# A change to a kernel

A Trainium2 kernel in raw Bass. Each change is traced through the code before it is run; then its result is given, and at the end why.

## The inputs

The reference program's inputs, by name, type and shape:

~~~text
L0_attn_x: float32 [8, 512, 128]
L0_attn_wq: float32 [128, 128]
L0_attn_bq: float32 [128]
L0_attn_wk: float32 [128, 128]
L0_attn_bk: float32 [128]
L0_attn_wv: float32 [128, 128]
L0_attn_bv: float32 [128]
L0_attn_wc: float32 [128, 128]
L0_attn_bc: float32 [128]
L0_ffn_router_w: float32 [8, 128]
L0_ffn_router_b: float32 [8]
L0_ffn_experts_inter: float32 [7, 128, 512]
L0_ffn_experts_out: float32 [7, 512, 128]
L1_attn_Wq: float32 [128, 128]
L1_attn_bq: float32 [128]
L1_attn_Wk: float32 [128, 128]
L1_attn_bk: float32 [128]
L1_attn_Wv: float32 [128, 128]
L1_attn_bv: float32 [128]
L1_attn_Wo: float32 [128, 128]
L1_attn_bo: float32 [128]
L1_ffn_signatures_raw: float32 [64, 128]
L1_ffn_knot_values: float32 [8]
L1_ffn_temperature: float32 [1]
L1_ffn_compress_w1: float32 [128, 32]
L1_ffn_compress_b1: float32 [32]
L1_ffn_compress_w2: float32 [32, 2]
L1_ffn_compress_b2: float32 [2]
L1_ffn_spline_w1: float32 [64, 2, 16]
L1_ffn_spline_b1: float32 [64, 16]
L1_ffn_spline_w2: float32 [64, 16, 1]
L1_ffn_spline_b2: float32 [64, 1]
L1_ffn_directions: float32 [64, 128]
L1_ffn_norm_gamma: float32 [128]
L1_ffn_norm_beta: float32 [128]
L1_ffn_output_scale: float32 [1]
L2_attn_Wq: float32 [128, 1024]
L2_attn_Wk: float32 [128, 1024]
L2_attn_Wv: float32 [128, 1024]
L2_attn_Wo: float32 [1024, 128]
L2_attn_bo: float32 [128]
L2_ffn_W: float32 [32, 128, 128]
L2_ffn_b: float32 [32, 128]
L2_ffn_ids: int32 [8]
L2_ffn_weights: float32 [8]
L3_attn_Wq: float32 [128, 128]
L3_attn_bq: float32 [128]
L3_attn_Wk: float32 [128, 128]
L3_attn_bk: float32 [128]
L3_attn_Wv: float32 [128, 128]
L3_attn_bv: float32 [128]
L3_ffn_gate_w: float32 [8, 128]
L3_ffn_w_up: float32 [8, 128, 512]
L3_ffn_w_down: float32 [8, 512, 128]
~~~

## The kernel

This version passes the check below. Parts that the changes do not touch are left out, as marked.

~~~python
from collections import namedtuple
from contextlib import ExitStack
import numpy as np
import concourse.bass as bass
import concourse.mybir as mybir
F32 = mybir.dt.float32
BF16 = mybir.dt.bfloat16
I32 = mybir.dt.int32
ALU = mybir.AluOpType
ACT = mybir.ActivationFunctionType
AX = mybir.AxisListType
P = 128
D = 128
B, L = 8, 512
TB = L // P
NT = B * TB
BT = 4
# ... lines 18 to 28 left out
    def free(self, ins):
        ins.then_inc(self.sem, 1)
        self.n += 1
# ... lines 32 to 35 left out
def semaphores(nc, names):
    for n in names.split():
        if n not in ALL_SEMS.made:
            ALL_SEMS.made[n] = ALL_SEMS.ctx.enter_context(nc.semaphore(n))
    return namedtuple("Semaphores", names)(*[ALL_SEMS.made[n] for n in names.split()])
# ... lines 41 to 46 left out
    def __init__(self, nc, ctx, G, s, tag, psum=None, n=1):
        sb = lambda name, shape, dt=F32: ctx.enter_context(nc.sbuf_tensor(f"{tag}_{name}", shape, dt))
        self.nc, self.G, self.s = nc, G, s
        self.n, self.tiles = n, n * TB
        self.xb = sb("xb", [P, self.tiles, D])
# ... lines 52 to 55 left out
        self.xn = sb("xn", [P, self.tiles, D])
# ... lines 57 to 69 left out
    def tile_statistics(self, dve, do, src, k=0):
        for t in range(k * TB, k * TB + TB):
            do.free(dve.bn_stats(self.stats[:, t, :], src[:, t, :]))
    def aggregate(self, dve, do, k=0):
# ... lines 74 to 79 left out
    def scale(self, dve, turn, src, dst, k=0):
        dve.wait_ge(self.s.rstd_ready, turn)
        for t in range(k * TB, k * TB + TB):
            dve.tensor_scalar(dst[:, t, :], src[:, t, :], self.mv[:, t, 0:1], self.rstd[:, t:t + 1],
                              ALU.subtract, ALU.mult).then_inc(self.s.xn_ready, 1)
# ... lines 85 to 105 left out
    sb = lambda n, shape, dt=F32: ctx.enter_context(nc.sbuf_tensor(n, shape, dt))
    G = Shared()
    G.x, G.minus_half = sb("x", [P, NT + TB, D]), sb("minus_half", [P, TB])
    G.ident, G.ident16 = sb("ident", [P, P]), sb("ident16", [P, P], BF16)
    G.WcT, G.bcomb = sb("WcT", [D, D]), sb("bcomb", [P, D])
    G.M, G.gateT = sb("M", [D, KINDS, D]), sb("gateT", [D, KINDS])
    G.route = sb("route", [D, KINDS + NCT + COMP_H])
    G.table = sb("table", [NCT, T_ALL])
    G.knots, G.inv_temp, G.out_scale = sb("knots", [P, KINDS]), sb("inv_temp", [P, 1]), sb("out_scale", [P, 1])
    G.cb1, G.cw2, G.cb2 = sb("cb1", [P, COMP_H]), sb("cw2", [P, 2, COMP_H]), sb("cb2", [P, 2])
    G.half_gamma, G.half_beta, G.desc = sb("half_gamma", [P, D]), sb("half_beta", [P, D]), sb("desc", [P, KINDS])
# ... lines 117 to 136 left out
            def _(act):
                load_linear(act)
                load_spline(act)
                load_segment(act)
                act.wait_ge(linear.gate_loaded, 16)
                act.wait_ge(segment.seg_loaded, 128)
# ... lines 143 to 158 left out
            def _(pe):
                pe.wait_ge(s.made, 1)
                turn_adapters(pe)
                multiply_linear(pe)
            @block.vector
            def _(dve):
                combine_adapters(dve)
                make_signatures(dve)
                copy_linear(dve)
# ... lines 168 to 174 left out
            def _(sp):
                for q in range(4):
                    sp.dma_start(out.rearrange("b (t p) d -> p (b t) d", p=P)[
                        :, q * NT // 4:(q + 1) * NT // 4, :],
                        G.x[:, q * NT // 4:(q + 1) * NT // 4, :]).then_inc(s.stored, 16)
                sp.wait_ge(s.stored, 64)
# ... lines 181 to 199 left out
        do = Chain(dve, s.sum_chain)
# ... lines 201 to 217 left out
        N = Norm(nc, ctx, G, s, tag, n=NB)
# ... lines 219 to 235 left out
                def _(pool):
                    N.gpsimd(pool)
                @block.scalar
                def _(act):
                    N.scalar(act)
# ... lines 241 to 270 left out
    E, I = up.shape[0], up.shape[1]
# ... lines 272 to 295 left out
    G.before = ctx.enter_context(nc.sbuf_tensor("before", [P, KINDS, KINDS], F32))
# ... lines 297 to 300 left out
        pool.affine_select(out=G.before[:], in_=G.before[:], compare_op=ALU.is_gt, fill=0.0, base=0,
                           pattern=[[1, KINDS], [-1, KINDS]], channel_multiplier=0
                           ).then_inc(s.before_made, 1)
# ... lines 304 to 309 left out
        sb = lambda n, shape, dt=F32: ctx.enter_context(nc.sbuf_tensor(f"{tag}_{n}", shape, dt))
# ... lines 311 to 313 left out
        N = Norm(nc, ctx, G, s, tag, [psT[:]], n=NB)
# ... lines 315 to 361 left out
                def _(pool):
                    N.gpsimd(pool)
                @block.scalar
                def _(act):
                    N.scalar(act)
                    act.wait_ge(s.shifted, 1)
                    act.activation(probs[:], probs[:], ACT.Exp).then_inc(s.exp_ready, 1)
# ... lines 369 to 386 left out
    sb = lambda n, shape, dt=F32: ctx.enter_context(nc.sbuf_tensor(n, shape, dt))
    G.routerT, G.router_b = sb("routerT", [D, KINDS]), sb("router_b", [P, KINDS])
    G.upto, G.ones = sb("upto", [P, P]), sb("ones", [P, P])
    G.batch_no = sb("batch_no", [P, NT])
# ... lines 391 to 397 left out
        pool.affine_select(out=G.upto[:], in_=G.ones[:], compare_op=ALU.is_ge, fill=0.0, base=0,
                           pattern=[[1, P]], channel_multiplier=-1).then_inc(s.upto_made, 1)
# ... lines 400 to 405 left out
    I = inp["L0_ffn_experts_inter"].shape[2]
# ... lines 407 to 409 left out
        sb = lambda n, shape, dt=F32: ctx.enter_context(nc.sbuf_tensor(f"{tag}_{n}", shape, dt))
# ... lines 411 to 454 left out
                    def _(pool):
                        N.gpsimd(pool)
                    @block.scalar
                    def _(act):
                        N.scalar(act)
                        act.wait_ge(s.xnT_ready, NB)
                        act.activation(xnT_all[:, bass.ds(b * (NB * L), NB * L)], N.xnT[:], ACT.Copy).then_inc(s.a_chain, 1)
                        act.wait_ge(s.shifted, 1)
                        act.activation(probs[:], probs[:], ACT.Exp).then_inc(s.exp_ready, 1)
# ... lines 464 to 546 left out
                    def _(sp):
                        for e in range(E):
                            sp.dma_start(weight[:, e, :], rows_dram[e, bass.ds(b * L, L)].partition_broadcast(P)
                                         ).then_inc(s.weights_here, 16)
                        sp.wait_ge(s.weights_here, 16 * E)
                    @block.scalar
                    def _(act):
                        act.activation(xm[:], xnT_all[:, bass.ds(b * L, L)], ACT.Copy).then_inc(s.x_here, 1)
                        act.wait_ge(s.hidden_used, E * C)
                        act.activation(sumT[:], sumT_ps[:], ACT.Copy).then_inc(s.sumT_ready, 1)
# ... lines 557 to 596 left out
    sb = lambda n, shape, dt=F32: ctx.enter_context(nc.sbuf_tensor(n, shape, dt))
    G.seg_w = {n: sb(f"seg_{n}", [D, D]) for n in ("wq", "wk", "wv", "wc")}
    G.seg_bq, G.seg_bk = sb("seg_bq", [D, 1]), sb("seg_bk", [D, 1])
    G.seg_bv, G.seg_bc = sb("seg_bv", [P, D]), sb("seg_bc", [P, D])
    G.seg_P = sb("seg_P", [P, SB, TB, P])
# ... lines 602 to 613 left out
def segment_attention(nc, G, tag):
    SEG = 32
    NS = L // SEG
    ST = P // SEG
    SCALE = float(np.float32(1.0) / np.sqrt(np.float32(8)))
    with ExitStack() as ctx:
        sb = lambda n, shape, dt=F32: ctx.enter_context(nc.sbuf_tensor(f"{tag}_{n}", shape, dt))
        pb = lambda n: [ctx.enter_context(nc.psum_tensor(f"{tag}_ps_{n}{j}", [P, 512], F32)) for j in range(SB)]
# ... lines 622 to 624 left out
        N = Norm(nc, ctx, G, s, tag, [x[:] for x in k_ps], n=SB)
# ... lines 626 to 628 left out
        pT = sb("pT", [P, SB, TB, SEG])
# ... lines 630 to 634 left out
        with nc.Fori(0, B // SB) as b:
            with nc.Block() as block:
                @block.vector
                def _(dve):
# ... lines 639 to 666 left out
                    for j in batches:
# ... lines 668 to 672 left out
                        for i in range(ST):
                            rows = slice(i * SEG, (i + 1) * SEG)
# ... lines 675 to 701 left out
                def _(pool):
                    N.gpsimd(pool)
# ... lines 704 to 766 left out
T_ALL = T_DIR + D
def spline_prepare(nc, own, G, inp):
# ... lines 769 to 787 left out
    def make(pool):
        pool.iota(G.desc[:], pattern=[[-1, KINDS]], base=KINDS, channel_multiplier=0,
                  allow_small_or_imprecise_dtypes=True).then_inc(s.desc_made, 1)
        pool.wait_ge(s.desc_made, 1)
    def signatures(dve):
        do = Chain(dve, s.sp_chain)
# ... lines 794 to 813 left out
def spline_ffn(nc, G, tag):
    NR = KINDS + NCT + COMP_H
    with ExitStack() as ctx:
        sb = lambda n, shape, dt=F32: ctx.enter_context(nc.sbuf_tensor(f"{tag}_{n}", shape, dt))
# ... lines 818 to 828 left out
                    def _(dve):
                        do = Chain(dve, s.v_chain)
                        N.vector(dve, do, b)
                        dve.wait_ge(s.xn_ready, WT)
                        do(dve.tensor_copy(xn_all[:, tiles, :], N.xn[:]))
                    @block.gpsimd
                    def _(pool):
                        N.gpsimd(pool)
                    @block.scalar
                    def _(act):
                        N.scalar(act)
                        for k in range(NB):
                            act.wait_ge(s.route_psum, k + 1)
                            act.activation(route[:, bass.ds(b * WT + k * TB, TB), :], r_ps[k % 2][:, :, 0:NR], ACT.Copy
                                           ).then_inc(s.a_chain, 1)
# ... lines 844 to 856 left out
        with ExitStack() as own:
            so = lambda n, shape, dt=F32: own.enter_context(nc.sbuf_tensor(f"{tag}_{n}", shape, dt))
# ... lines 859 to 928 left out
        with ExitStack() as own:
            so = lambda n, shape, dt=F32: own.enter_context(nc.sbuf_tensor(f"{tag}_{n}", shape, dt))
# ... lines 931 to 935 left out
            rows, xnb, cb = so("rows", [P, WT, T_ALL]), so("xnb", [P, WT, D]), so("cb", [P, WT, 2])
# ... lines 937 to 967 left out
                    def _(pool):
                        N.gpsimd(pool)
# ... lines 970 to 999 left out
H, W8 = 16, 8
LANE = 64
SHIFT = 6 * W8
PRODUCTS = (("h", "h"), ("h", "m"), ("m", "h"), ("h", "l"), ("l", "h"), ("m", "m"))
def narrow_prepare(nc, ctx, G, inp, k):
    sb = lambda n, shape, dt=F32: ctx.enter_context(nc.sbuf_tensor(f"n{k}_{n}", shape, dt))
    R = f"L{k}_attn_"
    G.nw = sb("w", [D, 3 * D])
    G.nb = sb("b", [P, 3 * D])
# ... lines 1009 to 1011 left out
        G.nwo, G.nbo = sb("wo", [D, D]), sb("bo", [P, D])
        G.rope = sb("rope", [P, 2, TB, W8 // 2])
        loads += [(G.nwo[:], inp[R + "Wo"]), (G.nbo[:], row_layout(inp[R + "bo"])), (G.rope[:], inp["rope"])]
    G.lanes = [sb(f"lanes{i}", [P, TB, 2 * H, LANE], BF16) for i in range(2)]
    G.v_pad = [sb(f"v_pad{i}", [P, TB, H, 32]) for i in range(2)]
# ... lines 1017 to 1020 left out
            def _(sp):
                for to, of in loads:
                    sp.dma_start(to, of).then_inc(s.nw_loaded, 16)
                sp.wait_ge(s.nw_loaded, 16 * len(loads))
            @block.gpsimd
            def _(pool):
                do = Chain(pool, s.lanes_cleared)
                do.free(pool.memset(G.v_pad[0][:], 0.0))
                do(pool.memset(G.v_pad[1][:], 0.0))
                for i in range(2):
                    do(pool.memset(G.v_pad[i][:, :, :, W8], 1.0))
            @block.vector
            def _(dve):
                do = Chain(dve, s.lanes_set)
                do.free(dve.memset(G.lanes[0][:], 0.0))
                do(dve.memset(G.lanes[1][:], 0.0))
                for i in range(2):
                    do(dve.memset(G.lanes[i][:, :, H:, SHIFT:SHIFT + 3], 1.0))
        clear(nc, s)
def narrow_attention(nc, G, k, tag):
    once = k == 1
    QH = 4
    LAG = 2
    PLAG = 2
    HEADS = BT * H
    PAIRS = HEADS // 2
    SCALE = float(np.float32(1.0) / np.sqrt(np.float32(W8)))
    UNITS = HEADS * TB
    NA = 2 if once else 3
    BY_DVE = 3
    NP = 4
    NL, NF = 3, 3
    with ExitStack() as ctx:
        sb = lambda n, shape, dt=F32: ctx.enter_context(nc.sbuf_tensor(f"{tag}_{n}", shape, dt))
        pb = lambda n, shape, dt=F32: ctx.enter_context(nc.psum_tensor(f"{tag}_ps_{n}", shape, dt))
# ... lines 1056 to 1060 left out
        sa = [pb(f"a{i}", [P, 512]) for i in range(NA)]
        st = [pb(f"t{i}", [P, 512]) for i in range(2)]
        lanesT_ps = pb("lanesT", [P, 2, L], BF16)
        shifted_ps = pb("shiftedT", [P, 2, L], BF16) if once else None
        o_ps, ot_ps = pb("o", [P, L]), pb("ot", [P, TB, P])
        ot_flat = ot_ps[:].rearrange("p t k -> p (t k)")
        N = Norm(nc, ctx, G, s, tag, [ot_flat])
# ... lines 1068 to 1071 left out
        neg_max = sb("neg_max", [P, UNITS])
        pT = sb("pT", [P, NP, L])
# ... lines 1074 to 1080 left out
        rows = [x[:].rearrange("p t h c -> p (t h) c") for x in G.lanes]
# ... lines 1082 to 1086 left out
        def norm_T(pe, j):
# ... lines 1088 to 1150 left out
        def copy_v(pool, do, j, buf):
            pool.wait_ge(s.qkv_added, TB * (j + 1))
            if j:
                pool.wait_ge(s.pv_done, TB * H * j)
            do(pool.tensor_copy(G.v_pad[buf][:, :, :, 0:W8], qkv[:, :, 2 * H:, :]))
            pool.engine_nop().then_inc(s.v_ready, 1)
# ... lines 1157 to 1165 left out
        def copy_xnT(act, j):
            act.wait_ge(s.xnT_psum, j + 1)
            if j:
                act.wait_ge(s.qkv_psum, TB * j)
            act.activation(N.xnT[:], ot_flat, ACT.Copy).then_inc(s.xnT_ready, 1)
        with nc.Block() as block:
            @block.tensor
            def _(pe):
                norm_T(pe, 0)
                for t in range(TB):
                    qkv_product(pe, 0, t, True)
# ... lines 1177 to 1189 left out
            def _(pool):
                do = Chain(pool, s.p_chain)
                reciprocal_std(pool, 0)
                copy_v(pool, do, 0, 0)
                copy_high(pool, do, 0, 0, 0)
                copy_high(pool, do, 0, 0, 1)
            @block.scalar
            def _(act):
                copy_xnT(act, 0)
        clear(nc, s)
        with nc.Fori(0, B // BT) as b:
            tiles_of = lambda j: bass.ds(b * (BT * TB) + j * TB, TB)
            with nc.Block() as block:
                @block.tensor
                def _(pe):
                    def lanes_T(g):
                        if g:
                            pe.wait_ge(s.lanesT_ready, g)
                        j, pair = divmod(g, H // 2)
# ... lines 1209 to 1220 left out
                    def scores(n):
# ... lines 1222 to 1238 left out
                    def by_keys(n):
                        h, kt = divmod(n, TB)
# ... lines 1241 to 1254 left out
                    def product(n):
                        h, kt = divmod(n, TB)
# ... lines 1257 to 1261 left out
                        at = 32 * (h % QH)
# ... lines 1263 to 1281 left out
                    def output(j):
# ... lines 1283 to 1327 left out
                def _(dve):
# ... lines 1329 to 1336 left out
                    def maximum(n):
                        dve.wait_ge(s.score_psum, n + 1)
                        dve.tensor_reduce(neg_max[:, n:n + 1], sa[n % NA][:], AX.X, ALU.max, negate=True
                                          ).then_inc(s.max_ready, 1)
# ... lines 1341 to 1348 left out
                    def divide(q):
# ... lines 1350 to 1353 left out
                        at = q % (H // QH) * QH
# ... lines 1355 to 1358 left out
                    def add_to_x(j):
# ... lines 1360 to 1414 left out
                def _(pool):
                    do = Chain(pool, s.p_chain)
                    def normalise_first(h):
# ... lines 1418 to 1421 left out
                        pool.engine_nop().then_inc(s.rest_ready, 1)
                    for h in range(HEADS):
# ... lines 1424 to 1432 left out
                        if once:
                            pool.wait_ge(s.max_ready, TB * (h + 1))
                            part = lambda i: G.lanes[j % 2][:, :, r, SHIFT + i]
# ... lines 1436 to 1440 left out
                            pool.wait_ge(s.p_chain, do.n)
                            pool.engine_nop().then_inc(s.shift_ready, 1)
# ... lines 1443 to 1445 left out
                def _(act):
# ... lines 1447 to 1451 left out
                    def first_exp(n):
                        act.wait_ge(s.max_ready, n + 1)
                        if n >= NF * TB:
                            act.wait_ge(s.keys_psum, TB * (n // TB - NF + 1))
                        act.activation(first[:, n // TB % NF, n % TB, :], sa[n % NA][:], ACT.Exp,
                                       bias=neg_max[:, n:n + 1], accum_out=sum1[:, n:n + 1]).then_inc(s.first_ready, 1)
                    def probs(n):
                        act.wait_ge(s.keys_psum, n + 1)
                        if n >= NP:
                            act.wait_ge(s.pv_done, n - NP + 1)
                        act.activation(pT[:, n % NP, :], st[n % 2][:], ACT.Exp).then_inc(s.probs_ready, 1)
                    def copy_sums(q):
                        act.wait_ge(s.pv_done, TB * QH * (q + 1))
                        if q:
                            act.wait_ge(s.sumsT_psum, q)
                        act.activation(oT[:], o_ps[:], ACT.Copy).then_inc(s.sums_ready, 1)
                    def copy_heads(j):
# ... lines 1469 to 1471 left out
                        act.activation(aoT[:], ot_flat, ACT.Copy).then_inc(s.aoT_ready, 1)
                    if once:
                        copy_shifted(0)
                    else:
                        for i in range(LAG * TB):
                            first_exp(i)
                    for h in range(HEADS):
                        j, r = divmod(h, H)
                        for i in range(TB):
                            probs(TB * h + i)
                            if not once and h + LAG < HEADS:
                                first_exp(TB * (h + LAG) + i)
                            if i == PLAG - 1 and h % QH == 0 and h:
                                copy_sums(h // QH - 1)
                            if i == 2 and once and h + 1 < HEADS:
                                copy_shifted(h + 1)
                        if once and j and r == 1:
                            copy_heads(j - 1)
                        if r == 3:
                            copy_xnT(act, j)
                    copy_sums(HEADS // QH - 1)
                    if once:
# ... lines 1494 to 1510 stand in the diff
                for n, w in G.ww.items():
                    sp.dma_start(w[:], inp["L2_attn_" + n]).then_inc(s.ww_loaded, 16)
                sp.dma_start(G.wwo[:], inp["L2_attn_Wo"].rearrange("(c p) d -> p c d", p=P)).then_inc(s.ww_loaded, 16)
                sp.dma_start(G.wbo[:], row_layout(inp["L2_attn_bo"])).then_inc(s.ww_loaded, 16)
# ... lines 1515 to 1544 stand in the diff
        o_ps = [pb(f"o{i}", [P, 512]) for i in range(2)]
        acc_ps, misc = pb("acc", [P, 512]), pb("misc", [P, 512])
# ... lines 1547 to 1554 stand in the diff
            if j:
                act.wait_ge(s.k_psum, PB * j)
                act.wait_ge(s.v_psum, 2 * TB * j)
            act.activation(xnT[buf][:], misc[:], ACT.Copy).then_inc(s.xnT_ready, 1)
        def v_product(pe, n, buf):
            t, half = n % (2 * TB) // 2, n % 2
            pe.matmul(misc[:], xnT[buf][:, t * P:(t + 1) * P], G.ww["Wv"][:, half * 512:(half + 1) * 512],
                      start=True, stop=True).then_inc(s.v_psum, 1)
# ... lines 1563 to 1569 stand in the diff
            @block.tensor
            def _(pe):
                N.tensor(pe)
                pe.wait_ge(s.xnT_ready, 1)
                for n in range(2 * TB):
                    if n:
                        pe.wait_ge(s.v_copied, n)
                    v_product(pe, n, 0)
            @block.vector
            def _(dve):
                do = Chain(dve, s.v_chain)
                do(dve.tensor_copy(N.xb[:], G.x[:, 0:TB, :]))
                N.tile_statistics(dve, do, N.xb)
                N.aggregate(dve, do)
                N.scale(dve, 1, N.xb, N.xn)
                for n in range(2 * TB):
                    copy_v(dve, n, 0)
            @block.gpsimd
            def _(pool):
                N.gpsimd(pool)
            @block.scalar
            def _(act):
                copy_xnT(act, 0, 0)
# ... lines 1593 to 1656 stand in the diff
                        if j and pair == 0:
                            pe.wait_ge(s.out_ready, j)
                        pe.matmul(acc_ps[:], G.wwo[:, pair, :], pairT[:, g % 2, :], start=(pair == 0),
# ... lines 1660 to 1711 stand in the diff
                def _(dve):
# ... lines 1713 to 1733 stand in the diff
                        dve.wait_ge(s.outT_psum, j + 1)
# ... lines 1735 to 1809 stand in the diff
                    def copy_out(j):
                        act.wait_ge(s.acc_done, PB * (j + 1))
# ... lines 1812 to 1837 stand in the diff
ALL = ("ffn0", "attn0", "ffn0", "ffn1", "attn1", "ffn1", "ffn2", "attn2", "ffn2", "ffn3", "attn3", "ffn3")
def program(nc, inp, out, stages=ALL):
    with ExitStack() as ctx:
        ALL_SEMS.ctx, ALL_SEMS.made = ctx, {}
        G = setup(nc, ctx, inp)
        for n, stage in enumerate(stages):
            tag = f"s{n}"
            if stage == "ffn0":
                capacity_experts_ffn(nc, G, inp, tag)
            elif stage == "attn0":
                segment_attention(nc, G, tag)
            elif stage == "ffn1":
                spline_ffn(nc, G, tag)
            elif stage in ("attn1", "attn3"):
# ... lines 1852 to 1890 left out
~~~

## The check

Each version is built for the chip and then run in the instruction-level simulator with its race detector on. The run must end, and the outputs must be finite and agree with the reference within bounds. A version can fail by a data race, a semaphore race, a deadlock, NaN or inf, wrong values, a read of memory that it has not written, or a refusal by the build. The simulator fills memory that was never written with NaN and refuses most reads of bytes that still belong to an earlier tile.

## Change 1, to the kernel above

~~~diff
--- before.py
+++ after.py
@@ -1494,17 +1494,17 @@
                         copy_heads(BT - 1)
             clear(nc, s)
 WH = 64
-PLACE_ROW = 64
+NS = 2
 def wide_prepare(nc, ctx, G, inp):
     sb = lambda n, shape, dt=F32: ctx.enter_context(nc.sbuf_tensor(f"w_{n}", shape, dt))
     I = H * WH
     G.ww = {n: sb(n, [D, I]) for n in ("Wq", "Wk", "Wv")}
     G.wwo, G.wbo = sb("wo", [P, I // P, D]), sb("bo", [P, D])
-    G.q_side = [sb(f"q_side{i}", [P, L]) for i in range(4)]
-    G.k_side = [sb(f"k_side{i}", [P, L]) for i in range(4)]
-    G.hide = sb("hide", [P, P], BF16)
+    G.alibi = sb("alibi", [P, H, L])
+    slopes = (np.float32(1.0) / np.float32((2.0 ** 8) ** (1.0 / H)) ** np.arange(1, H + 1, dtype=np.float32))
     with ExitStack() as own:
-        s = semaphores(nc, "ww_loaded sides_ready")
+        s = semaphores(nc, "ww_loaded distance_ready alibi_ready")
+        distance = own.enter_context(nc.sbuf_tensor("w_distance", [P, L], F32))
         with nc.Block() as block:
             @block.sync
             def _(sp):
@@ -1515,30 +1515,32 @@
                 sp.wait_ge(s.ww_loaded, 80)
             @block.gpsimd
             def _(pool):
-                do = Chain(pool, s.sides_ready)
-                for t in G.q_side + G.k_side:
-                    do.free(pool.memset(t[:], 0.0))
-                do(pool.memset(G.hide[:], 0.0))
-                for t in G.k_side:
-                    do(pool.iota(t[PLACE_ROW:PLACE_ROW + 1, :], pattern=[[1, L]], base=0, channel_multiplier=0,
-                                 allow_small_or_imprecise_dtypes=True))
-                do(pool.affine_select(out=G.hide[:], in_=G.hide[:], compare_op=ALU.is_ge, fill=-1e30, base=0,
-                                      pattern=[[-1, P]], channel_multiplier=1))
+                do = Chain(pool, s.distance_ready)
+                do(pool.iota(distance[:], pattern=[[-1, L]], base=(TB - 1) * P, channel_multiplier=1,
+                             allow_small_or_imprecise_dtypes=True))
+                do(pool.affine_select(out=distance[:], in_=distance[:], compare_op=ALU.is_ge, fill=-1e30,
+                                      base=(TB - 1) * P, pattern=[[-1, L]], channel_multiplier=1))
+            @block.vector
+            def _(dve):
+                dve.wait_ge(s.distance_ready, 2)
+                for h in range(H):
+                    dve.tensor_scalar(G.alibi[:, h, :], distance[:], float(slopes[h]), None, ALU.mult
+                                      ).then_inc(s.alibi_ready, 1)
+                dve.wait_ge(s.alibi_ready, H)
         clear(nc, s)
 def wide_attention(nc, G, tag):
     SCALE = float(WH) ** -0.5
-    slopes = (np.float32(1.0) / np.float32((2.0 ** 8) ** (1.0 / H)) ** np.arange(1, H + 1, dtype=np.float32))
     LAG = 2
-    HEADS, PAIRS, PB = BT * H, BT * H // 2, H // 2
-    UNITS = HEADS * TB
-    NS = 4
-    NF, NP = 3, 3
-    V_PERIODS = (6, 8, 10, 12)
+    PB = H // 2
+    PAIRS = BT * PB
+    PU = 2 * TB
+    UNITS = PAIRS * PU
+    NF, NP = 3, 8
     with ExitStack() as ctx:
         sb = lambda n, shape, dt=F32: ctx.enter_context(nc.sbuf_tensor(f"{tag}_{n}", shape, dt))
         pb = lambda n, shape, dt=F32: ctx.enter_context(nc.psum_tensor(f"{tag}_ps_{n}", shape, dt))
         s = semaphores(nc, "v_chain p_chain var_ready rstd_ready xn_ready xnT_psum xnT_ready v_psum v_copied q_psum "
-                       "q_ready k_psum k_ready slope_set score_psum max_ready first_ready normal_ready keys_psum "
+                       "q_ready k_psum k_ready score_psum max_ready first_ready inverse_ready normal_ready keys_psum "
                        "probs_ready pv_done pair_ready acc_done out_ready outT_psum x_added")
         sa = [pb(f"a{i}", [P, 512]) for i in range(2)]
         st = [pb(f"t{i}", [P, 512]) for i in range(2)]
@@ -1547,8 +1549,10 @@
         N = Norm(nc, ctx, G, s, tag, [misc[:]])
         xnT = [N.xnT, sb("xnT1", [P, L])]
         vw = [sb(f"v{i}", [P, TB, H * WH]) for i in range(2)]
-        neg_max, total, rec = sb("neg_max", [P, UNITS]), sb("total", [P, UNITS]), sb("rec", [P, HEADS, TB])
-        e, pT = sb("e", [P, NF, TB, L]), sb("pT", [P, NP, L])
+        q_side = [sb(f"q_side{i}", [P, L]) for i in range(NS)]
+        k_side = [sb(f"k_side{i}", [P, L]) for i in range(NS)]
+        neg_max, total, rec = sb("neg_max", [P, UNITS]), sb("total", [P, UNITS]), sb("rec", [P, UNITS])
+        e, pT = sb("e", [P, NF, PU, L]), sb("pT", [P, NP, L])
         pairT, outT, t1 = sb("pairT", [P, 2, L]), sb("outT", [D, L]), sb("t1", [P, TB, D])
         def copy_xnT(act, j, buf):
             act.wait_ge(s.xnT_psum, j + 1)
@@ -1563,7 +1567,7 @@
         def copy_v(dve, n, buf):
             dve.wait_ge(s.v_psum, n + 1)
             if n >= 2 * TB:
-                dve.wait_ge(s.pv_done, TB * H * (n // (2 * TB)))
+                dve.wait_ge(s.pv_done, PU * PB * (n // (2 * TB)))
             t, half = n % (2 * TB) // 2, n % 2
             dve.tensor_copy(vw[buf][:, t, half * 512:(half + 1) * 512], misc[:]).then_inc(s.v_copied, 1)
         with nc.Block() as block:
@@ -1593,64 +1597,66 @@
         clear(nc, s)
         with nc.Fori(0, B // BT) as b:
             tiles_of = lambda j: bass.ds(b * (BT * TB) + j * TB, TB)
+            width = lambda t: (t + 1) * P
             with nc.Block() as block:
                 @block.tensor
                 def _(pe):
                     def project_q(g):
                         j, pair = divmod(g, PB)
-                        h = 2 * g
+                        jp, r = divmod(g - LAG - 2, PB)
                         if g:
-                            pe.wait_ge(s.k_ready, h)
-                        period = h - 3
-                        jp, r = divmod(period - 1, H)
-                        if r == 2 and jp > 0:
-                            pe.wait_ge(s.x_added, jp)
-                        if r == 4:
-                            pe.wait_ge(s.xnT_ready, jp + 1)
-                        if r in V_PERIODS:
-                            pe.wait_ge(s.v_copied, 2 * TB * jp + 2 * V_PERIODS.index(r) + 2)
-                        if j:
+                            pe.wait_ge(s.k_ready, g)
+                        if g >= LAG + 2:
+                            if r == 1 and jp:
+                                pe.wait_ge(s.x_added, jp)
+                            if r == 3:
+                                pe.wait_ge(s.xnT_ready, jp + 1)
+                            if r >= 4:
+                                pe.wait_ge(s.v_copied, 2 * TB * jp + 2 * (r - 4) + 2)
+                        if j and pair == 0:
                             pe.wait_ge(s.xnT_ready, j)
                         pe.matmul(misc[:], G.ww["Wq"][:, pair * P:(pair + 1) * P], xnT[j % 2][:], start=True, stop=True
                                   ).then_inc(s.q_psum, 1)
                     def project_k(g):
-                        pe.wait_ge(s.q_ready, 2 * g + 2)
                         j, pair = divmod(g, PB)
+                        pe.wait_ge(s.q_ready, g + 1)
                         pe.matmul(misc[:], G.ww["Wk"][:, pair * P:(pair + 1) * P], xnT[j % 2][:], start=True, stop=True
                                   ).then_inc(s.k_psum, 1)
-                    def scores(n):
-                        h, t = divmod(n, TB)
-                        pe.wait_ge(s.q_ready, h + 1)
-                        pe.wait_ge(s.k_ready, h + 1)
-                        pe.wait_ge(s.slope_set, h + 1)
-                        if n >= 2:
-                            pe.wait_ge(s.first_ready, n - 1)
-                        now, w = slice(t * P, (t + 1) * P), (t + 1) * P
-                        pe.matmul(sa[n % 2][:, 0:w], G.q_side[h % NS][:, now], G.k_side[h % NS][:, 0:w],
-                                  start=True, stop=False)
-                        pe.matmul(sa[n % 2][:, now], G.ident16[:], G.hide[:], start=False, stop=True
-                                  ).then_inc(s.score_psum, 1)
-                    def by_keys(n):
-                        h, kt = divmod(n, TB)
-                        pe.wait_ge(s.normal_ready, TB * (h + 1))
-                        if n >= 2:
-                            pe.wait_ge(s.probs_ready, n - 1)
-                        for t in range(kt, TB):
-                            last = pe.transpose(st[n % 2][:, t * P:(t + 1) * P], e[:, h % NF, t, kt * P:(kt + 1) * P],
-                                                G.ident[:])
-                        last.then_inc(s.keys_psum, 1)
-                    def product(n):
-                        h, kt = divmod(n, TB)
-                        pe.wait_ge(s.probs_ready, n + 1)
-                        g = h // 2
-                        if g >= 2 and h % 2 == 0 and kt == 0:
+                    def scores(g, t):
+                        pe.wait_ge(s.q_ready, g + 1)
+                        pe.wait_ge(s.k_ready, g + 1)
+                        for a in range(2):
+                            n = PU * g + 2 * t + a
+                            if n >= 2:
+                                pe.wait_ge(s.max_ready, n - 1)
+                            rows = slice(a * WH, (a + 1) * WH)
+                            pe.matmul(sa[a][:, 0:width(t)], q_side[g % NS][rows, t * P:(t + 1) * P],
+                                      k_side[g % NS][rows, 0:width(t)], start=True, stop=True
+                                      ).then_inc(s.score_psum, 1)
+                    def by_keys(g, kt):
+                        if kt == 0:
+                            pe.wait_ge(s.normal_ready, PU * (g + 1))
+                        for a in range(2):
+                            n = PU * g + 2 * kt + a
+                            if n >= 2:
+                                pe.wait_ge(s.probs_ready, n - 1)
+                            for t in range(kt, TB):
+                                last = pe.transpose(st[a][:, t * P:(t + 1) * P], e[:, g % NF, 2 * t + a, kt * P:(kt + 1) * P],
+                                                    G.ident[:])
+                            last.then_inc(s.keys_psum, 1)
+                    def products(g, kt):
+                        j, pair = divmod(g, PB)
+                        pe.wait_ge(s.probs_ready, PU * g + 2 * kt + 2)
+                        if g >= 2 and kt == 0:
                             pe.wait_ge(s.pair_ready, g - 1)
-                        if n and n % (TB * H) == 0:
-                            pe.wait_ge(s.v_copied, 2 * TB * (h // H))
-                        on, at = slice(kt * P, L), WH * (h % 2)
-                        c = (h % H) * WH
-                        pe.matmul(o_ps[g % 2][at:at + WH, on], vw[h // H % 2][:, kt, c:c + WH], pT[:, n % NP, on],
-                                  start=(kt == 0), stop=(kt == TB - 1)).then_inc(s.pv_done, 1)
+                        if j and pair == 0 and kt == 0:
+                            pe.wait_ge(s.v_copied, 2 * TB * j)
+                        on = slice(kt * P, L)
+                        for a in range(2):
+                            c = (2 * pair + a) * WH
+                            pe.matmul(o_ps[g % 2][a * WH:(a + 1) * WH, on], vw[j % 2][:, kt, c:c + WH],
+                                      pT[:, (PU * g + 2 * kt + a) % NP, on],
+                                      start=(kt == 0), stop=(kt == TB - 1)).then_inc(s.pv_done, 1)
                     def output(g):
                         pe.wait_ge(s.pair_ready, g + 1)
                         j, pair = divmod(g, PB)
@@ -1660,52 +1666,54 @@
                                   stop=(pair == PB - 1)).then_inc(s.acc_done, 1)
                     def out_T(j):
                         pe.wait_ge(s.out_ready, j + 1)
-                        pe.wait_ge(s.k_ready, min(HEADS, H * (j + 1) + 4))
+                        if j + 1 < BT:
+                            pe.wait_ge(s.k_ready, PB * (j + 1) + LAG + 3)
+                        else:
+                            pe.wait_ge(s.v_copied, 2 * TB * BT)
                         for t in range(TB):
                             last = pe.transpose(misc[:, t * P:(t + 1) * P], outT[:, t * P:(t + 1) * P], G.ident[:])
                         last.then_inc(s.outT_psum, 1)
                     def norm_T(j):
                         pe.wait_ge(s.xn_ready, TB * (j + 1))
-                        pe.wait_ge(s.k_ready, H * j + 8)
+                        pe.wait_ge(s.k_ready, PB * j + 3 + LAG + 2)
                         for t in range(TB):
                             last = pe.transpose(misc[:, t * P:(t + 1) * P], N.xn[:, t, :], G.ident[:])
                         last.then_inc(s.xnT_psum, 1)
-                    project_q(0)
-                    project_k(0)
-                    for i in range(TB):
-                        scores(i)
-                    project_q(1)
-                    project_k(1)
-                    for i in range(TB, LAG * TB):
-                        scores(i)
-                    for h in range(HEADS):
-                        j, r = divmod(h, H)
-                        n = TB * h
+                    for g in range(LAG + 1):
+                        project_q(g)
+                        project_k(g)
+                        if g < LAG:
+                            for t in range(TB):
+                                scores(g, t)
+                    for g in range(PAIRS):
+                        j, r = divmod(g, PB)
                         for i in range(TB):
-                            by_keys(n + i)
-                            if h + LAG < HEADS:
-                                scores(n + LAG * TB + i)
-                            if n + i:
-                                product(n + i - 1)
-                            if i == 0 and h % 2 == 1 and (h + 3) // 2 < PAIRS:
-                                project_q((h + 3) // 2)
-                            if i == 2 and h % 2 == 1 and (h + 3) // 2 < PAIRS:
-                                project_k((h + 3) // 2)
-                            if i == 1 and h % 2 == 1 and h > 1:
-                                output((h - 3) // 2)
-                            if r in V_PERIODS and i in (0, 2):
-                                v = 2 * V_PERIODS.index(r) + i // 2
-                                if i:
-                                    pe.wait_ge(s.v_copied, 2 * TB * j + v)
-                                else:
-                                    pe.wait_ge(s.k_ready, min(HEADS, H * j + r + 4 - r % 2))
+                            by_keys(g, i)
+                            if g + LAG < PAIRS:
+                                scores(g + LAG, i)
+                            if i:
+                                products(g, i - 1)
+                            elif g:
+                                products(g - 1, TB - 1)
+                            if i == 0 and g + LAG + 1 < PAIRS:
+                                project_q(g + LAG + 1)
+                            if i == 1 and g + LAG + 1 < PAIRS:
+                                project_k(g + LAG + 1)
+                            if i == 2 and g:
+                                output(g - 1)
+                            if i == 2 and r == 1 and j:
+                                out_T(j - 1)
+                            if i == 2 and r == 3:
+                                norm_T(j)
+                            if i >= 2 and r >= 4:
+                                v = 2 * TB * j + 2 * (r - 4) + i - 2
+                                if i == 2:
                                     pe.wait_ge(s.xnT_ready, j + 1)
-                                v_product(pe, 2 * TB * j + v, (j + 1) % 2)
-                        if j and r == 2:
-                            out_T(j - 1)
-                        if r == 4:
-                            norm_T(j)
-                    product(UNITS - 1)
+                                    pe.wait_ge(s.k_ready, min(PAIRS, g + LAG + 2))
+                                if v:
+                                    pe.wait_ge(s.v_copied, v)
+                                v_product(pe, v, (j + 1) % 2)
+                    products(PAIRS - 1, TB - 1)
                     output(PAIRS - 1)
                     out_T(BT - 1)
                 @block.vector
@@ -1713,21 +1721,29 @@
                     do = Chain(dve, s.v_chain)
                     def copy_k(g):
                         dve.wait_ge(s.k_psum, g + 1)
-                        for i in range(2):
-                            h = 2 * g + i
-                            if h >= NS:
-                                dve.wait_ge(s.score_psum, TB * (h - NS + 1))
-                            dve.tensor_copy(G.k_side[h % NS][0:WH, :], misc[i * WH:(i + 1) * WH, :]).then_inc(s.k_ready, 1)
-                    def maximum(n):
-                        dve.wait_ge(s.score_psum, n + 1)
-                        dve.tensor_reduce(neg_max[:, n:n + 1], sa[n % 2][:, 0:(n % TB + 1) * P], AX.X, ALU.max,
-                                          negate=True).then_inc(s.max_ready, 1)
-                    def normalise_probs(h):
-                        dve.wait_ge(s.first_ready, TB * (h + 1))
-                        do(dve.reciprocal(rec[:, h, :], total[:, TB * h:TB * h + TB]))
-                        for t in range(TB):
-                            part = e[:, h % NF, t, 0:(t + 1) * P]
-                            dve.tensor_scalar(part, part, rec[:, h, t:t + 1], None, ALU.mult).then_inc(s.normal_ready, 1)
+                        if g >= NS:
+                            dve.wait_ge(s.score_psum, PU * (g - NS + 1))
+                        dve.tensor_copy(k_side[g % NS][:], misc[:]).then_inc(s.k_ready, 1)
+                    def bias_and_maximum(g, t):
+                        if g >= NF and t == 0:
+                            dve.wait_ge(s.keys_psum, PU * (g - NF + 1))
+                        for a in range(2):
+                            n = PU * g + 2 * t + a
+                            h = 2 * (g % PB) + a
+                            dve.wait_ge(s.score_psum, n + 1)
+                            dve.tensor_tensor_reduce(e[:, g % NF, 2 * t + a, 0:width(t)], sa[a][:, 0:width(t)],
+                                                     G.alibi[:, h, (TB - 1 - t) * P:L], -1.0, 3e38, ALU.add, ALU.min,
+                                                     neg_max[:, n:n + 1]).then_inc(s.max_ready, 1)
+                    def invert(g):
+                        dve.wait_ge(s.first_ready, PU * (g + 1))
+                        n = PU * g
+                        dve.reciprocal(rec[:, n:n + PU], total[:, n:n + PU]).then_inc(s.inverse_ready, 1)
+                        dve.wait_ge(s.inverse_ready, g + 1)
+                    def normalise_probs(g, t):
+                        for a in range(2):
+                            n = PU * g + 2 * t + a
+                            part = e[:, g % NF, 2 * t + a, 0:width(t)]
+                            dve.tensor_scalar(part, part, rec[:, n:n + 1], None, ALU.mult).then_inc(s.normal_ready, 1)
                     def add_to_x(j):
                         x = G.x[:, tiles_of(j), :]
                         do(dve.tensor_tensor(t1[:], x, G.wbo[:].unsqueeze(1).to_broadcast([P, TB, D]), ALU.add))
@@ -1735,75 +1751,67 @@
                         dve.tensor_tensor(x, misc[:].rearrange("p (t d) -> p t d", d=D), t1[:], ALU.add
                                           ).then_inc(s.x_added, 1)
                         dve.wait_ge(s.x_added, j + 1)
-                    copy_k(0)
-                    for i in range(TB):
-                        maximum(i)
-                    copy_k(1)
-                    for i in range(TB, LAG * TB):
-                        maximum(i)
-                    normalise_probs(0)
-                    for h in range(HEADS):
-                        j, r = divmod(h, H)
-                        if h + 1 < HEADS:
-                            normalise_probs(h + 1)
+                    for g in range(LAG + 1):
+                        copy_k(g)
+                        if g < LAG:
+                            for t in range(TB):
+                                bias_and_maximum(g, t)
+                    invert(0)
+                    for t in range(TB):
+                        normalise_probs(0, t)
+                    for g in range(PAIRS):
+                        j, r = divmod(g, PB)
                         for i in range(TB):
-                            if h + LAG < HEADS:
-                                maximum(TB * (h + LAG) + i)
-                            if i == 2 and h % 2 == 1 and (h + 3) // 2 < PAIRS:
-                                copy_k((h + 3) // 2)
-                            if r == 0 and i == 1:
+                            if g + LAG < PAIRS:
+                                bias_and_maximum(g + LAG, i)
+                            if g + 1 < PAIRS:
+                                if i == 0:
+                                    invert(g + 1)
+                                normalise_probs(g + 1, i)
+                            if i == 1 and g + LAG + 1 < PAIRS:
+                                copy_k(g + LAG + 1)
+                            if i == 2 and r == 1 and j:
+                                add_to_x(j - 1)
+                            if i >= 2 and r >= 4:
+                                copy_v(dve, 2 * TB * j + 2 * (r - 4) + i - 2, (j + 1) % 2)
+                            if i == 3 and r == 1:
                                 do(dve.tensor_copy(N.xb[:], G.x[:, tiles_of(j + 1), :]))
-                            if r == 0 and i == 3:
                                 N.tile_statistics(dve, do, N.xb)
-                            if r == 1 and i == 3:
+                            if i == 0 and r == 2:
                                 N.aggregate(dve, do)
-                            if r in V_PERIODS and i in (0, 2):
-                                copy_v(dve, 2 * TB * j + 2 * V_PERIODS.index(r) + i // 2, (j + 1) % 2)
-                        if r == 3:
-                            if j:
-                                dve.wait_ge(s.xnT_psum, j)
-                            N.scale(dve, j + 1, N.xb, N.xn)
-                        if j and r == 2:
-                            add_to_x(j - 1)
+                            if i == 2 and r == 2:
+                                if j:
+                                    dve.wait_ge(s.xnT_psum, j)
+                                N.scale(dve, j + 1, N.xb, N.xn)
                     add_to_x(BT - 1)
                 @block.gpsimd
                 def _(pool):
-                    do = Chain(pool, s.p_chain)
-                    for h in range(HEADS):
-                        j, r = divmod(h, H)
-                        if r == 5:
-                            N.gpsimd(pool, j + 1)
-                            pool.wait_ge(s.rstd_ready, j + 1)
-                        if h >= NS:
-                            pool.wait_ge(s.score_psum, TB * (h - NS + 1))
-                        do(pool.memset(G.q_side[h % NS][PLACE_ROW:PLACE_ROW + 1, :], -float(slopes[r])))
-                        pool.engine_nop().then_inc(s.slope_set, 1)
+                    for j in range(BT):
+                        N.gpsimd(pool, j + 1)
                 @block.scalar
                 def _(act):
                     def copy_q(g):
                         act.wait_ge(s.q_psum, g + 1)
-                        for i in range(2):
-                            h = 2 * g + i
-                            if h >= NS:
-                                act.wait_ge(s.score_psum, TB * (h - NS + 1))
-                            act.activation(G.q_side[h % NS][0:WH, :], misc[i * WH:(i + 1) * WH, :], ACT.Copy,
-                                           scale=SCALE).then_inc(s.q_ready, 1)
-                    def exps(n):
-                        h, t = divmod(n, TB)
-                        act.wait_ge(s.max_ready, n + 1)
-                        if h >= NF:
-                            act.wait_ge(s.keys_psum, TB * (h - NF + 1))
-                        w = (t + 1) * P
-                        act.activation(e[:, h % NF, t, 0:w], sa[n % 2][:, 0:w], ACT.Exp, bias=neg_max[:, n:n + 1],
-                                       accum_out=total[:, n:n + 1]).then_inc(s.first_ready, 1)
-                    def copy_probs(n):
-                        act.wait_ge(s.keys_psum, n + 1)
-                        if n >= NP:
-                            act.wait_ge(s.pv_done, n - NP + 1)
-                        on = slice(n % TB * P, L)
-                        act.activation(pT[:, n % NP, on], st[n % 2][:, on], ACT.Copy).then_inc(s.probs_ready, 1)
+                        if g >= NS:
+                            act.wait_ge(s.score_psum, PU * (g - NS + 1))
+                        act.activation(q_side[g % NS][:], misc[:], ACT.Copy, scale=SCALE).then_inc(s.q_ready, 1)
+                    def exps(g, t):
+                        for a in range(2):
+                            n = PU * g + 2 * t + a
+                            act.wait_ge(s.max_ready, n + 1)
+                            part = e[:, g % NF, 2 * t + a, 0:width(t)]
+                            act.activation(part, part, ACT.Exp, bias=neg_max[:, n:n + 1], scale=-1.0,
+                                           accum_out=total[:, n:n + 1]).then_inc(s.first_ready, 1)
+                    def copy_probs(g, kt):
+                        for a in range(2):
+                            n = PU * g + 2 * kt + a
+                            act.wait_ge(s.keys_psum, n + 1)
+                            if n >= NP:
+                                act.wait_ge(s.pv_done, n - NP + 1)
+                            on = slice(kt * P, L)
+                            act.activation(pT[:, n % NP, on], st[a][:, on], ACT.Copy).then_inc(s.probs_ready, 1)
                     def copy_pair(g):
-                        act.wait_ge(s.pv_done, TB * 2 * (g + 1))
+                        act.wait_ge(s.pv_done, PU * (g + 1))
                         if g >= 2:
                             act.wait_ge(s.acc_done, g - 1)
                         act.activation(pairT[:, g % 2, :], o_ps[g % 2][:], ACT.Copy).then_inc(s.pair_ready, 1)
@@ -1812,26 +1820,25 @@
                         if j:
                             act.wait_ge(s.outT_psum, j)
                         act.activation(outT[:], acc_ps[:], ACT.Copy).then_inc(s.out_ready, 1)
-                    copy_q(0)
-                    for i in range(TB):
-                        exps(i)
-                    copy_q(1)
-                    for i in range(TB, LAG * TB):
-                        exps(i)
-                    for h in range(HEADS):
-                        j, r = divmod(h, H)
+                    for g in range(LAG + 1):
+                        copy_q(g)
+                        if g < LAG:
+                            for t in range(TB):
+                                exps(g, t)
+                    for g in range(PAIRS):
+                        j, r = divmod(g, PB)
                         for i in range(TB):
-                            copy_probs(TB * h + i)
-                            if h + LAG < HEADS:
-                                exps(TB * (h + LAG) + i)
-                            if i == 0 and h % 2 == 1 and (h + 3) // 2 < PAIRS:
-                                copy_q((h + 3) // 2)
-                            if i == 1 and h % 2 == 0 and h:
-                                copy_pair(h // 2 - 1)
-                        if j and r == 1:
-                            copy_out(j - 1)
-                        if r == 4:
-                            copy_xnT(act, j, (j + 1) % 2)
+                            copy_probs(g, i)
+                            if g + LAG < PAIRS:
+                                exps(g + LAG, i)
+                            if i == 0 and g + LAG + 1 < PAIRS:
+                                copy_q(g + LAG + 1)
+                            if i == 1 and g:
+                                copy_pair(g - 1)
+                            if i == 2 and r == 0 and j:
+                                copy_out(j - 1)
+                            if i == 2 and r == 3:
+                                copy_xnT(act, j, (j + 1) % 2)
                     copy_pair(PAIRS - 1)
                     copy_out(BT - 1)
             clear(nc, s)
~~~

### Trace

1. Hunks in order.
- Constants: `PLACE_ROW` goes and the module-level `NS = 2` arrives. `G.q_side`, `G.k_side` and `G.hide` are replaced by `G.alibi` [P,16,512]. `distance`, `distance_ready` and `alibi_ready` are added.
- `wide_prepare`: Pool builds `distance` and DVE builds 16 scaled copies.
- `wide_attention`: work is counted in pairs (`PB`=8, `PAIRS`=32, `PU`=8, `UNITS`=256). `e` is [P,3,8,512], `pT` has 8 slots, and the sides become two stage-local slots. `slope_set` goes and `inverse_ready` arrives.
- `copy_v`: the `pv_done` threshold is rewritten.
- PE: q, k, scores, transposes, products and most waits on `misc` are rewritten.
- DVE: `bias_and_maximum` (tensor_tensor_reduce) and `invert` are new, `normalise_probs` is rewritten, and the schedule moves.
- Pool: memsets go and only four `N.gpsimd` turns remain.
- ACT: `exps` works in place in `e`, and the schedule moves.

2. Is the bias the same function? Distance is 384+p-l, with -1e30 where negative. Tile t reads columns (3-t)*128 to 511, so column c gives 128t+p-c, that is i-j. For t=0 the slice is 384:512, width 128; for t=3 it is 0:512. Both match `width(t)`. The old bias was -slope*j from `PLACE_ROW`. The new one is slope*(i-j), different only by a row constant, which softmax removes. Head index `2 * (g % PB) + a` covers 0 to 15. The masked values stay finite because every slope is at most 1.

3. Does the sign survive? The reduction stores -(s+bias) in `e`, and min from 3e38 gives -max. Then `scale=-1.0, bias=neg_max` gives exp(s+bias-max). Masked elements become exp of a huge negative number, 0, and total is at least 1. This reads the positional arguments as scale, initial value, op0, op1, accumulator; the Trainium skill does not say the builder's order. The input pair is one PSUM and one SBUF tensor, which the skill's PSUM page allows (at most one tensor input from PSUM).

4. Preparation: Pool's two chained ops raise `distance_ready` to 2 and DVE waits for 2. DVE's final wait for 16 precedes the clear. `alibi` is written before any stage reads it.

5. Scores and `sa`. Unit n=8g+2t+a uses bank a, and a wait for `max_ready` n-1 means unit n-2 was read. At n=2 that is 1; at n=255 it is 254. ACT no longer reads `sa`, so losing `first_ready` there removes nothing. The two heads use rows 0:64 and 64:128, hence different row tiles, but write different banks. The PSUM page's hazard about row tiles in one bank is avoided.

6. Sides. `copy_q(g)` and `copy_k(g)` wait for `score_psum` 8(g-1). For g=2 that is 8, all of pair 0; for g=31 it is 240, through pair 29. In loop trip g, side g+3 is filled while scores of g+2 use the other slot. Neither wait can stall: scores(g+1,3) were issued in trip g-1.

7. `misc`, the shared bank. Trip g issues project_q(g+3) at i=0 and project_k(g+3) at i=1.
- K waits `q_ready` g+4, and next Q waits `k_ready` g+4.
- At g=9, `out_T(0)` waits `k_ready` 8+5=13=g+4. The next project_q has index 13, 13-4=9, r=1, jp=1, and waits `x_added` 1.
- At g=3, `norm_T(0)` waits 7=g+4. project_q(7) gives r=3 and waits `xnT_ready` 1.
- At g=4, v_product(0) waits `xnT_ready` 1 and `k_ready` 8; v=1 waits `v_copied` 1; project_q(8) waits 2. That is both copies.
- At g=28 to 31 projections end: v 24 to 31 wait `k_ready` min(32, ...) and the earlier copies, and `out_T(3)` waits `v_copied` 32.
Every handover has a wait on its reader.

8. xnT and vw. `copy_xnT` for j=1 writes xnT[0] after `k_psum` 8 and `v_psum` 8, so all batch-0 projections are over. Batch 1's project_q(8) in trip 5 waits `xnT_ready` 1. `copy_v` n=8 overwrites vw[0] after `pv_done` 64, exactly 8 pairs of 8. Products of pair 8 wait `v_copied` 8. j=3 refills buffer 0 for the next Fori trip.

9. `e` and `rec`. bias(3,0) reuses slot 0 after `keys_psum` 8, all of pair 0. exps(g) waits per unit. invert(g) waits `first_ready` 8(g+1) and then its own `inverse_ready`, which guards the same-engine scalar read the VectorE page warns of. by_keys(g,0) waits `normal_ready` 8(g+1), with later kt covered.

10. `st`, `pT`, `o_ps`. Transposes of unit n wait `probs_ready` n-1. pT slot n%8 waits `pv_done` n-7, and increments come in unit order because products issue kt then a. Two interleaved groups share `o_ps[g % 2]`: does one start clear the other? The outputs are partitions 0:64 and 64:128, and the PSUM page puts the zero region at the written quadrants, so no. Reuse waits `pair_ready` g-1; pairT waits `acc_done` g-1.

11. Could the engines lock? Trip g=8, i=2: ACT runs copy_probs, exps(10,2), then copy_out(0), waiting `acc_done` 8. PE reaches output(7) after by_keys(8,2) (needs copy_probs(8,1)), scores(10,2) (needs DVE's bias(10,1)), and products(8,1). `pair_ready` 8 came at ACT i=1. That closes. Output(8) in trip 9 waits `out_ready` 1, already given.
At g=9, DVE add_to_x(0) waits `outT_psum` 1; PE needs `k_ready` 13, given at DVE i=1. In the prologue, project_k(2) waits `q_ready` 3, after ACT's exps(1,3), which needs only bias(1,3). No cycle.

12. Norm turns: aggregate is at r=2,i=0 and scale at r=2,i=2, with Pool between them. The removed `rstd_ready` wait on Pool is replaced by order through DVE: the next `var_ready` follows a scale that waited for `rstd_ready`. The body of `N.gpsimd` is left out. Scale for j≥1 waits `xnT_psum` j before overwriting xn.

13. Space. Wide stage: alibi 32, weights 16.5, e 48, pT 16, vw 32, sides 8, pairT/outT/t1 8, xnT1 and Norm about 8, statistics 3, x 18: about 190 KiB of roughly 208. KINDS, T_DIR and the lifetime of other prepared buffers are left out, so the total cannot be formed. PSUM remains 8 banks.

14. Weighing. No ordering or value fault appears. The riskiest new access is the DVE write into `e[:, g % NF, ...]`, closed by `dve.wait_ge(s.keys_psum, PU * (g - NF + 1))`. What remains is unseen space and the builder's treatment of the new reduction. The forecast is a pass.

Verdict before the run: it passes the check (chance of passing: 77 in 100).

### Result

The version passed the check. It also gave the right result on a Trainium2 chip.

## Why change 1 passed

A near version failed with a data race:

~~~text
PsumBankConflict: PSUM bank conflict (core 0): PE WRITE(s7_ps_misc) and the earlier DVE READ(s7_ps_misc) both use PSUM bank 7, partitions 0-31, and nothing orders them: the earlier instruction is DVE instruction #3833 and engine PE is only synchronized with DVE instructions through #3832.
Prior Instruction I-13498 : DVE TensorCopy wait:S[pv_done]>=192 out=[dt.float32@s7_v0_set+1536:[[4096, 128], [1, 512]]] in=[dt.float32@s7_ps_misc_set:[[512, 128], [1, 512]]]  update:S[v_copied]++1
[cut]
~~~

From that version to this one:

~~~diff
--- before.py
+++ after.py
@@ -1711,5 +1711,5 @@
                                     pe.wait_ge(s.xnT_ready, j + 1)
                                     pe.wait_ge(s.k_ready, min(PAIRS, g + LAG + 2))
-                                else:
+                                if v:
                                     pe.wait_ge(s.v_copied, v)
                                 v_product(pe, v, (j + 1) % 2)
~~~

The tightest place is the bank `misc`, shared by projections, transposes and v products. The deciding rule comes from the message and the PSUM page: a PE write needs an order after the DVE read of the same bank and partitions.

In most trips `project_q` already waits for the earlier copies. Its last call is in g=28 (index 31). In g=29 `scores(31, 1)` still orders the copy of v=25, through `max_ready`. In g=30 nothing incidental is left. `by_keys(30, 0)` waits `normal_ready` 248, but DVE runs `normalise_probs(30, 3)` just before the copy of v=27. `k_ready` 32 was also reached earlier.

The v=28 product is then protected only by `if v: pe.wait_ge(s.v_copied, v)`, which waits for all 28 copies.

The near version had `else:` there, so i=2 had no such wait. Its message fits: `pv_done` 192 = 64·3 means j=3, and `s7_v0_set+1536` is t=1, half 1, so v=27. PE known only through #3832, one instruction before #3833, fits the `normal_ready` order. The PE writer is cut from the message; it is likely v=28.

The trace in hindsight. Step 7 decided it: it names "the earlier copies" as the wait for v 24 to 31, though it never shows that g=30 depends on that wait alone. One false phrase in step 7: "At g=28 to 31 projections end". With `g + LAG + 1 < PAIRS`, g=28 still issues pair 31; only g=29 to 31 issue none. Step 3 guessed the reduction's argument order, step 12 rested on the left-out `N.gpsimd`, and step 13 could not form the space total; the pass settles these for this build, and the chip run gave the right result.

To carry over. When work moves onto a shared PSUM bank in a software-pipelined loop, check the last trips, where guarded projections and scores stop and their incidental waits vanish, and find for each write a wait that covers the immediately preceding read of that bank.
